# A change to a kernel

A Trainium2 kernel in raw Bass for eight cores. Each change is traced through the code before it is run; then its result is given, and at the end why.

## The inputs

From the reference program:

~~~python
kernel_name = 'mk_perceiver_d1_seqx_r4_2c4d3d'
~~~

The reference program's inputs, by name, type and shape, before any split over the cores:

~~~text
x: float32 [32, 64, 256]
ctx_1024: float32 [32, 1601, 256]
fside_1x16xSxS2_0: float32 [1, 16, 64, 1601]
L0_xattn_wq: float32 [256, 16, 16]
L0_xattn_bq: float32 [16, 16]
L0_xattn_wk: float32 [256, 16, 16]
L0_xattn_bk: float32 [16, 16]
L0_xattn_wv: float32 [256, 16, 16]
L0_xattn_bv: float32 [16, 16]
L0_xattn_wo: float32 [16, 16, 256]
L0_xattn_bo: float32 [256]
L0_attn_Wq: float32 [256, 2048]
L0_attn_Wk: float32 [256, 256]
L0_attn_Wv: float32 [256, 256]
L0_attn_Wg: float32 [256, 96]
L0_attn_Wo: float32 [2048, 256]
L0_ffn_W_router: float32 [256, 8]
L0_ffn_b_router: float32 [8]
L0_ffn_W1: float32 [8, 256, 1024]
L0_ffn_b1: float32 [8, 1024]
L0_ffn_W2: float32 [8, 1024, 256]
L0_ffn_b2: float32 [8, 256]
~~~

## The kernel

This version passes the check below. Parts that the changes do not touch are left out, as marked.

~~~python
from contextlib import ExitStack
import numpy as np
import concourse.bass as bass
from concourse import mybir
F32 = mybir.dt.float32
F32R = mybir.dt.float32r
ALU = mybir.AluOpType
ACT = mybir.ActivationFunctionType
AX = mybir.AxisListType
P = 128
NCORES = 8
B_ALL, LQ, D = 32, 64, 256
B = B_ALL // NCORES
S = 1601
TOK = B * LQ
NT = TOK // P
KC = D // P
# ... lines 18 to 20 left out
H, HD = 16, 16
NPAIR = H // 2
QH, NQ = 4, H // 4
PR = 2 * HD
SR = 3 * PR
NU = B * NQ
# ... lines 27 to 29 left out
NCOL = len(COLS)
ST = -(-S // P)
LAST = S - (ST - 1) * P
TB = -(-ST // 2)
PIECES = 2 * NCOL
PARTS = [(k, slice(*of)) for of in ((0, HALVES[1][0]), (HALVES[1][0], SP)) for k in range(KC)]
NEAR = {0: [3, 4], 1: [5], 2: [6], 3: [7]}
FAR = {5: [0, 1], 6: [2]}
EXP_AT = {1: (0, 0), 2: (0, 1), 4: (1, 0), 5: (1, 1)}
C_AT = {(0, 3): 0, (0, 6): 1, (1, 0): 2, (1, 1): 3}
PROJECTIONS = [("k", 0, j) for j in range(NCOL)] + [("v", f) for f in range(TB)] + [("k", 1, j) for j in range(NCOL)]
PROJECT_AT = dict(zip([(1, f) for f in range(2, 2 + NCOL)] + [(2, f) for f in range(TB)] + [(3, f) for f in range(NCOL)], PROJECTIONS))
# ... lines 42 to 44 left out
SUMS_AT, FOLD_AT, CT_AT = 1, 3, 5
NH, KV, DH = 32, 4, 64
GH = NH // KV
QC = NH * DH // P
CH = GH // 2
UNITS = NT * KV
# ... lines 51 to 53 left out
FILL_AT = {(1, 2): (0, 0), (1, 3): (0, 1), (1, 4): (1, 0), (1, 5): (1, 1), (1, 6): (2, 1), (2, 0): (3, 0), (2, 1): (3, 1),
           (2, 2): (4, 0), (2, 3): (4, 1), (3, 5): (5, 0), (3, 6): (5, 1), (NQ, 0): (6, 0), (NQ, 1): (6, 1)}
KEEP_AT = {(1, 4): 0, (1, 6): 1, (2, 0): 2, (2, 2): 3, (2, 4): 4, (NQ, 0): 5, (NQ, 2): 6}
GATES_AT, MASK_AT = (2, 1), (1, 5)
FIRST_SCORES_AT, FIRST_TOPS_AT = {(2, 4): 0, (2, 6): 1, (NQ, 2): 2}, {(2, 6): 0, (3, 1): 1, (NQ, 2): 2}
FIRST_EXPS_AT = {(3, 0): [(0, 0)], (3, 1): [(0, 1)], (3, 3): [(1, 0)], (3, 5): [(1, 1)], (NQ, 2): [(2, 0), (2, 1)]}
FIRST_SCALE_AT = {(3, 4): (0,), (3, 5): (1,)}
FIRST_TURN_AT, FIRST_TURNED_AT = {(NQ, 0): 0, (NQ, 1): 1}, {(NQ, 1): [0, 1]}
FIRST = 2
IN_HALVES = (UNITS - 2, UNITS - 1)
FILL_AFTER = {1: [0, 1], 2: [2, 3, 4], 3: [5, 6]}
PROJECTED = max(FILL_AFTER) + 1
FIRST_SUMS_AT, FIRST_NORM_AT, TURN_FIRST_AT, KEEP_FIRST_AT = KV + 2, KV + 3, KV + 4, KV + 5
SUM_STEPS = 2
LN = 3
MASKED = -1.0e30
NE, FF = 8, 1024
# ... lines 71 to 73 left out
class Region:
    def __init__(self, at, end):
        self.at, self.end = at, end
# ... lines 77 to 81 left out
def rows_of(t):
    return P if t < ST - 1 else LAST
def layer_norm(dve, nc, x_all, stats, mv, std, xn, chain, std_ready):
    for j in range(NT):
        nc.vector.bn_stats(stats[:, j, :], x_all[:, j, :]).then_inc(chain, 1)
    for j in range(NT):
        dve.wait_ge(chain, j + 1)
        nc.vector.bn_aggr(mv[:, j, :], stats[:, j, :]).then_inc(chain, 1)
    dve.wait_ge(chain, 2 * NT)
    nc.vector.tensor_scalar(std[:, :], mv[:, :, 1], EPS, None, ALU.add).then_inc(chain, 1)
    dve.wait_ge(std_ready, 1)
    for j in range(NT):
        last = nc.vector.tensor_scalar(xn[:, j, :], x_all[:, j, :], mv[:, j, 0:1], std[:, j:j + 1],
                                       ALU.subtract, ALU.mult)
    return last
def layer_norm_root(pool, nc, std, minus_half, chain, std_ready):
    pool.wait_ge(chain, 2 * NT + 1)
    nc.gpsimd.tensor_tensor(std[:, :], std[:, :], minus_half[:, :], ALU.pow).then_inc(std_ready, 1)
def cross_attention(nc, dram, sb, bank, sem, keep):
    ident, heads, x_all, bo_x = keep.ident, keep.heads, keep.x_all, keep.bo_x
    early, scored, late = keep.early, keep.scored, keep.late
    pair = lambda where, name, shape: [sb(where, name + part, shape, F32R) for part in ("_high", "_low")]
    cT_high = sb(early, "cT_high", [P, KC, SP], F32R)
    low_at = early.at
    cT = [cT_high, sb(early, "cT_low", [P, KC, SP], F32R)]
# ... lines 107 to 112 stand in the diff
    bias = sb(scored, "bias", [P, NPAIR, S])
# ... lines 114 to 120 stand in the diff
    raw_out = [sb(late, f"raw_out{r}", [P, 2, LQ]) for r in range(2)]
    by_query = sb(late, "by_query", [P, NPAIR, HD])
    fold, pairmask = sb(late, "fold", [P, QH, HD]), sb(late, "pairmask", [P, 2, LQ])
    bk, bv, bq = sb(late, "bk", [P, KC]), sb(late, "bv", [P, 2]), sb(late, "bq", [P, KC])
    top = [sb(late, f"top{r}", [P, 2, NCOL]) for r in range(2)]
    neg_max = [sb(late, f"neg_max{r}", [P, 2]) for r in range(2)]
    total = [sb(late, f"total{r}", [P, 2, 2]) for r in range(2)]
    inverse = [sb(late, f"inverse{r}", [P, 2]) for r in range(2)]
    stats, mv, std = sb(late, "q_stats", [P, NT, 6]), sb(late, "q_mv", [P, NT, 2]), sb(late, "q_std", [P, NT])
    wq, rows_q = sb(keep.starting, "wq", [P, KC, D]), sb(keep.starting, "rows_q", [P, KC, TOK])
    xn, xnT = sb(keep.starting, "q_xn", [P, NT, D]), sb(keep.starting, "q_xnT", [P, KC, TOK])
    score_bank, turn_bank, proj_bank, out_bank = bank[0:2], bank[2:4], bank[4:6], bank[6:8]
    wk_loaded, wv_loaded, x_loaded, wq_loaded = sem("wk_loaded"), sem("wv_loaded"), sem("x_loaded"), sem("wq_loaded")
    ident_loaded, bk_loaded, q_loaded, bo_loaded = sem("ident_loaded"), sem("bk_loaded"), sem("q_loaded"), sem("bo_loaded")
    late_loaded, bias_loaded = sem("late_loaded"), [sem(f"bias_loaded{a}") for a in range(NQ)]
    w_step, bq_ready = sem("w_step"), sem("bq_ready")
    half_ready, chain, std_ready, normed = sem("half_ready"), sem("q_chain"), sem("q_std_ready"), sem("q_normed")
    xT_filled, xT_kept, q_filled, q_kept = sem("q_xT_filled"), sem("q_xT_kept"), sem("q_filled"), sem("q_kept")
    q_stacked = [sem(f"q_stacked{a}") for a in range(2)]
    c_loaded, c_high, c_ready = [sem(f"c_loaded{i}") for i in range(2 * KC)], sem("c_high"), sem("c_ready")
    qs_high, raw_ready, qs_ready = sem("qs_high"), sem("raw_ready"), sem("qs_ready")
    p_filled, k_high, p_kept = sem("c_projected"), sem("k_high"), sem("c_projection_kept")
    stacked = [[sem(f"stacked{r}_{i}") for i in range(2)] for r in range(2)]
    s_filled, s_read = sem("s_filled"), sem("s_read")
    max_ready, exp_done = sem("max_ready"), sem("exp_done")
    sums_step, sums_taken = sem("sums_step"), sem("sums_taken")
    t_filled = [sem(f"t_filled{r}") for r in range(2)]
    t_kept = [sem(f"t_kept{r}") for r in range(2)]
    t_used = [sem(f"t_used{r}") for r in range(2)]
    out_filled, out_read, folded, scaled = sem("out_filled"), sem("out_read"), sem("folded"), sem("scaled")
    ct_turned, ct_ready = sem("ct_turned"), sem("ct_ready")
    ONE, TWO = 1, 2
    STACK_PARTS = 3
    FULL = 16 * STACK_PARTS
# ... lines 155 to 160 stand in the diff
        return b * len(PROJECTIONS) + PROJECTIONS.index(event)
    def projected(b, event):
        return before_projection(b, event) + 1
    def bank_of(b, event):
        return proj_bank[before_projection(b, event) % 2]
    def before_group(a, f):
        return (a, f - 1) if f else (a - 1, TB - 1)
    def after(b, a):
        return (b, a + 1) if a + 1 < NQ else (b + 1, 0)
    def unit(b, a):
        return b * NQ + a
    def tiles_of(f):
        return range(2 * f, min(2 * f + 2, ST))
    def sync(sp, meanwhile):
        chunked = lambda ap: ap.rearrange("(k p) n -> p k n", p=P)
        def load_context(b):
            if b:
                sp.wait_ge(p_filled, len(PROJECTIONS) * b)
            for i, (k, cols) in enumerate(PARTS):
                sp.dma_start(raw_c[:, k, cols], dram["ctxT"][b, k, :, cols]).then_inc(c_loaded[i], 16)
        def stack_keys(u, i):
            b, a = u // NQ, u % NQ
            sp.wait_ge(p_kept, projected(b, ("k", a // 2, NCOL - 1)))
# ... lines 184 to 186 left out
            for n, part in enumerate((KT[0], KT[0], KT[1])):
# ... lines 188 to 198 left out
        sp.dma_start(raw_wk[:, :, :], chunked(dram["wk"])).then_inc(wk_loaded, 16)
# ... lines 200 to 212 left out
        for u in range(2, NU):
            if u % NQ == 2 and u // NQ + 1 < B:
                load_context(u // NQ + 1)
# ... lines 216 to 219 left out
            meanwhile(sp, u)
    def gpsimd(pool):
        def context_low(b, i):
            if b and i == 0:
                pool.wait_ge(qs_ready, 2 * unit(b, 0))
# ... lines 225 to 228 left out
        def stack_queries(b, a):
            r, u = a % 2, unit(b, a)
            low = slice(PR, 2 * PR)
            q = lambda rows, i: queries[rows, 2 * a + i:2 * a + i + 1, b * LQ:(b + 1) * LQ].to_broadcast([rows.stop - rows.start, 2, LQ])
# ... lines 233 to 261 left out
        for b in range(B):
            stack_queries(b, 2)
            stack_queries(b, 3)
            if b + 1 < B:
                for i in range(2 * KC):
                    context_low(b + 1, i)
            if b + 1 < B:
                stack_queries(b + 1, 0)
                stack_queries(b + 1, 1)
    def tensor(pe, meanwhile):
        def three(to, left, right):
            todo = [(k, x, y) for k in range(KC) for x, y in ((0, 0), (0, 1), (1, 0))]
            for i, (k, x, y) in enumerate(todo):
                last = nc.tensor.matmul(to, left(k, x), right(k, y), start=(i == 0), stop=(i == len(todo) - 1))
            return last
        def project(b, event):
            n = before_projection(b, event)
            if event in (PROJECTIONS[0], PROJECTIONS[NCOL // 2]):
                pe.wait_ge(c_ready, 2 * KC * b + KC * (1 + PROJECTIONS.index(event) // 2))
            if n >= 2:
                pe.wait_ge(p_kept, n - 1)
            to = bank_of(b, event)
            if event[0] == "k":
                c, (at, n) = event[1], COLS[event[2]]
                last = three(to[:, 0:n], lambda k, x: wk[x][:, k, c * P:(c + 1) * P], lambda k, y: cT[y][:, k, at:at + n])
            else:
                for t in tiles_of(event[1]):
                    n = rows_of(t)
                    last = three(to[0:n, (t % 2) * D:(t % 2 + 1) * D],
                                 lambda k, x: cT[x][:, k, t * P:t * P + n], lambda k, y: wv[y][:, k, :])
            last.then_inc(p_filled, 1)
        def project_queries(c):
            for k in range(KC):
                last = nc.tensor.matmul(turn_bank[c][:, 0:TOK], wq[:, k, c * P:(c + 1) * P], xnT[:, k, :], start=(k == 0), stop=(k == KC - 1))
            last.then_inc(q_filled, 1)
        def piece(b, a, m):
            u = unit(b, a)
            i, (at, n) = m // NCOL, COLS[m % NCOL]
            if m == 0:
                pe.wait_ge(qs_ready, 2 * u + 2)
            if m % NCOL == 0:
                pe.wait_ge(stacked[u % 2][i], FULL * (u // 2 + 1))
            pe.wait_ge(s_read, PIECES * u + m - 1 + TWO)
            nc.tensor.matmul(score_bank[m % 2][:, 0:n], QS[u % 2][0:SR, i, :, :], stack[0:SR, u % 2, i, at:at + n],
                             start=True, stop=True).then_inc(s_filled, 1)
        def turn(b, a, f):
            u = unit(b, a)
            r, before = turn_of(b, a, f)
            if f == 0:
                pe.wait_ge(exp_done, 4 * u + 3)
            if f == SECOND_AT:
                pe.wait_ge(exp_done, 4 * u + 4)
            pe.wait_ge(t_kept[r], before + ONE)
            for t in tiles_of(f):
                n = rows_of(t)
                for i in range(2):
                    last = nc.tensor.transpose(turn_bank[r][0:n, (t % 2) * D + i * P:(t % 2) * D + (i + 1) * P],
                                               probs[a % 2][:, i, t * P:t * P + n], ident[:, :])
            last.then_inc(t_filled[r], 1)
        def weigh(b, a, f):
            r, before = turn_of(b, a, f)
            if a == 0:
                pe.wait_ge(p_kept, projected(b, ("v", f)))
            if f == 0:
                u = unit(b, a)
                pe.wait_ge(scaled, u - 1 + TWO)
                if a % 2:
                    pe.wait_ge(ct_ready, b + ONE)
            pe.wait_ge(t_kept[r], before + 1 + ONE)
            for t in tiles_of(f):
                n = rows_of(t)
# ... lines 333 to 339 stand in the diff
            for h in range(QH):
                last = nc.tensor.matmul(out_bank[a % 2][(h % 2) * LQ:(h % 2 + 1) * LQ, D + (h // 2) * HD:D + (h // 2 + 1) * HD],
                                        raw_out[a % 2][:, h % 2, :], fold[:, h, :], start=True, stop=True)
            last.then_inc(folded, 1)
# ... lines 344 to 369 stand in the diff
        for r in range(2):
            pe.sem_inc(t_kept[r], ONE)
        pe.wait_ge(ident_loaded, 16)
        pe.wait_ge(normed, 1)
        for k in range(KC):
            for j in range(NT):
                last = nc.tensor.transpose(out_bank[0][:, k * TOK + j * P:k * TOK + (j + 1) * P], xn[:, j, k * P:(k + 1) * P], ident[:, :])
        last.then_inc(xT_filled, 1)
        pe.wait_ge(wq_loaded, 16)
        pe.wait_ge(xT_kept, 1)
        project_queries(0)
        project_queries(1)
        pe.wait_ge(w_step, 2)
        for event in PROJECTIONS[:NCOL]:
            project(0, event)
        pe.wait_ge(w_step, 4)
        for f, event in enumerate(PROJECTIONS[NCOL:]):
            project(0, event)
            for m in FIRST_AT.get(f, []):
                piece(0, 0, m)
        pe.wait_ge(q_kept, KC)
        far = sum(FAR.values(), [])
        for m in far[:2]:
            piece(0, 1, m)
        turn(0, 0, 0)
# ... lines 395 to 402 stand in the diff
        turn_heads(B - 1)
        meanwhile(pe, NQ, 2)
    def keep_turned(eng, copy, b, a, f):
# ... lines 406 to 414 stand in the diff
            act.wait_ge(c_loaded[i], 16 * (b + 1))
            nc.scalar.copy(cT[0][:, k, cols], raw_c[:, k, cols]).then_inc(c_high, 1)
        def keep_k(b, c, j):
            at, n = COLS[j]
            if j == 0:
                for r in range(2):
                    for i in range(2):
                        if b or c:
                            act.wait_ge(stacked[r][i], FULL * (KC * b + c))
            act.wait_ge(p_filled, projected(b, ("k", c, j)))
            nc.scalar.activation(KT[0][:, at:at + n], bank_of(b, ("k", c, j))[:, 0:n], ACT.Identity,
                                 bias=bk[:, c:c + 1]).then_inc(k_high, 1)
        def keep_queries(c):
            act.wait_ge(q_filled, c + 1)
            nc.scalar.activation(rows_q[:, c, :], turn_bank[c][:, 0:TOK], ACT.Identity,
                                 bias=bq[:, c:c + 1], scale=float(HD) ** -0.5).then_inc(q_kept, 1)
        def exponentials(b, a, i, half):
            u, r = unit(b, a), a % 2
            at, to = HALVES[half]
            act.wait_ge(max_ready, 2 * u + i + 1)
            if i == 0 and half == 0:
                act.wait_ge(sums_taken, u - 1 + TWO)
            nc.scalar.activation(probs[r][:, i, at:to], probs[r][:, i, at:to], ACT.Exp, bias=neg_max[r][:, i:i + 1],
                                 accum_out=total[r][:, i, half:half + 1]).then_inc(exp_done, 1)
        def keep_product(b, a):
            u = unit(b, a)
            r, before = turn_of(b, a, TB - 1)
            act.wait_ge(t_used[r], before + 1)
            act.wait_ge(folded, u - 1 + TWO)
            nc.scalar.copy(raw_out[a % 2][:, :, :], out_bank[a % 2][:, 0:2 * LQ].rearrange("p (h q) -> p h q", h=2))\
                .then_inc(out_read, 1)
        def step(b, a):
            u = unit(b, a)
            for f in range(TB):
                if f + 1 < TB and f % 2:
                    keep_turned(act, nc.scalar.copy, b, a, f + 1)
                elif f + 1 == TB and u + 1 < NU:
                    keep_turned(act, nc.scalar.copy, *after(b, a), 0)
                if f == 0 and u:
                    keep_product((u - 1) // NQ, (u - 1) % NQ)
                if u + 1 < NU and f in EXP_AT:
                    exponentials(*after(b, a), *EXP_AT[f])
                if b + 1 < B and (a, f) in C_AT:
                    context_high(b + 1, C_AT[a, f])
                if b + 1 < B and PROJECT_AT.get((a, f), "v")[0] == "k":
                    keep_k(b + 1, *PROJECT_AT[a, f][1:])
                if b + 1 == B:
                    meanwhile(act, a, f)
# ... lines 463 to 469 left out
        nc.scalar.copy(xnT[:, :, :], out_bank[0][:, :].rearrange("p (k t) -> p k t", k=KC)).then_inc(xT_kept, 1)
# ... lines 471 to 478 left out
        for f, event in enumerate(PROJECTIONS[NCOL:]):
            if event[0] == "k":
                keep_k(0, *event[1:])
            for i, half in FIRST_EXP_AT.get(f, []):
                exponentials(0, 0, i, half)
        keep_turned(act, nc.scalar.copy, 0, 0, 0)
        for u in range(NU):
            step(u // NQ, u % NQ)
        keep_product(B - 1, NQ - 1)
        meanwhile(act, NQ, 1)
        meanwhile(act, NQ, 2)
    def vector(dve, meanwhile):
# ... lines 491 to 495 left out
        def keep_v(b, f):
            dve.wait_ge(p_filled, projected(b, ("v", f)))
# ... lines 498 to 505 left out
        def logits(b, a, m):
            u, r = unit(b, a), a % 2
# ... lines 508 to 512 left out
            if m == 0 and u >= 2:
                slot, before = turn_of(*divmod(u - 2, NQ), TB - 1)
                dve.wait_ge(t_filled[slot], before + 1)
# ... lines 516 to 523 left out
        def invert_sums(b, a):
            u, r = unit(b, a), a % 2
# ... lines 526 to 530 left out
        def scale_heads(b, a):
            u, r = unit(b, a), a % 2
# ... lines 533 to 539 left out
        def keep_heads(b):
            dve.wait_ge(ct_turned, b + 1)
            nc.vector.tensor_tensor(heads[:, :, b * LQ:(b + 1) * LQ], out_bank[1][:, 384:512].rearrange("p (h q) -> p h q", h=2),
                                    bv[:, :].rearrange("p (h x) -> p h x", x=1).to_broadcast([P, 2, LQ]), ALU.add).then_inc(ct_ready, 1)
        def step(b, a):
            u = unit(b, a)
            for f in range(TB):
                if f + 1 < TB and f % 2 == 0:
                    keep_turned(dve, nc.vector.tensor_copy, b, a, f + 1)
                for m in NEAR.get(f, []) if u + 1 < NU else []:
                    logits(*after(b, a), m)
                for m in FAR.get(f, []) if u + 2 < NU else []:
                    logits(*after(*after(b, a)), m)
                if f == SUMS_AT:
                    invert_sums(b, a)
                if f == FOLD_AT + 1 and u:
                    scale_heads((u - 1) // NQ, (u - 1) % NQ)
                if f == CT_AT + 1 and u and a == 0:
                    keep_heads(b - 1)
                if b + 1 < B and before_group(a, f) in PROJECT_AT:
                    keep_projected(b + 1, PROJECT_AT[before_group(a, f)])
                if b + 1 == B:
                    meanwhile(dve, a, f)
# ... lines 563 to 571 left out
        split_weights(wk, raw_wk, wk_loaded, 16, 0)
        for i in range(2 * KC - 1):
            k, cols = PARTS[i]
            dve.wait_ge(c_high, i + 1)
            nc.vector.tensor_tensor(cT[1][:, k, cols], raw_c[:, k, cols], cT[0][:, k, cols].bitcast(F32),
                                    ALU.subtract).then_inc(c_ready, 1)
        split_weights(wv, raw_wv, wv_loaded, 16, 2)
        for j in range(NCOL):
            keep_k(0, 0, j)
        for f, event in enumerate(PROJECTIONS[NCOL:]):
            keep_projected(0, event)
            for m in FIRST_AT.get(f, []):
                logits(0, 0, m)
        for m in sum(FAR.values(), []):
            logits(0, 1, m)
        dve.wait_ge(late_loaded, 2 * 16)
        for u in range(NU):
            step(u // NQ, u % NQ)
        meanwhile(dve, NQ, 0)
        scale_heads(B - 1, NQ - 1)
        keep_heads(B - 1)
        meanwhile(dve, NQ, 2)
    done = {"heads": (ct_ready, B + ONE), "projected": (p_filled, len(PROJECTIONS) * B), "kept": (p_kept, len(PROJECTIONS) * B), "queries": (qs_ready, 2 * NU), "scored": (s_read, PIECES * NU + TWO),
            "stacked": [(stacked[r][i], FULL * NU // 2) for r in range(2) for i in range(2)]}
    return Phase(sync, gpsimd, tensor, scalar, vector, done)
def gated_attention(nc, dram, sb, bank, sem, keep, cross):
# ... lines 598 to 604 stand in the diff
    xnT = [sb(where[j], f"a_xnT{j}", [P, KC, P]) for j in range(NT)]
    xn_twice = [sb(where[j], f"xn_twice{j}", [P, KC, 2, 2, LQ]) for j in range(NT)]
    KB = [sb(where[j], f"a_KB{j}", [P, KV, 2, 2, LQ]) for j in range(NT)]
    VB = [sb(where[j], f"a_VB{j}", [P, 2, KV, 2, DH]) for j in range(NT)]
    QT = [sb((stacked, scored)[j], f"a_QT{j}", [P, QC, P]) for j in range(NT)]
    raw_causal, causal = sb(stacked, "raw_causal", [P, GH * LQ]), sb(stacked, "causal", [P, GH * LQ], F32R)
    A = [sb(scored, f"A{r}", [P, GH, LQ]) for r in range(RING)]
    AT = [sb(scored, f"AT{r}", [P, CH, 2, LQ]) for r in range(2)]
    OT = [sb(scored, f"OT{r}", [P, CH, 2, LQ]) for r in range(2)]
    ident_r, at_last = sb(always, "ident_r", [P, P], F32R), sb(always, "at_last", [P, 1])
    stats = [sb(always, f"a_stats{j}", [P, 6]) for j in range(NT)]
    mv, std = [sb(always, f"a_mv{j}", [P, 2]) for j in range(NT)], [sb(always, f"a_std{j}", [P, 1]) for j in range(NT)]
    neg_top = [sb(always, f"a_neg_top{r}", [P, GH]) for r in range(RING)]
    total = [sb(always, f"a_total{r}", [P, GH]) for r in range(RING)]
    gate = [sb(always, f"gate{j}", [P, NH * 3]) for j in range(NT)]
    gate_near, gate_mean = sb(always, "gate_near", [P, NT, NH]), sb(always, "gate_mean", [P, NT, NH])
    score_bank, turn_bank, fill_bank, out_bank, h_bank, wo_bank = bank[0:2], bank[2:4], bank[4:6], bank[6], bank[7], bank[7]
    FILLS = [("k", 0), ("q", 0), ("g", 0), ("v", 0), ("q", 1), ("q", 2), ("q", 3)]
    ON_ACT = {("k", 0), ("g", 0), ("q", 1), ("q", 3)}
    w_loaded, wq_loaded, late_loaded = sem("a_w_loaded"), sem("a_wq_loaded"), sem("a_late_loaded")
    wo_x_loaded, wo_loaded, mask_ready, zeroed = sem("wo_x_loaded"), sem("wo_loaded"), sem("mask_ready"), sem("a_zeroed")
    h_filled, h_added = sem("h_filled"), sem("h_added")
# ... lines 627 to 633 left out
    t_filled, t_kept, o_filled, o_kept = sem("a_t_filled"), sem("a_t_kept"), sem("o_filled"), sem("o_kept")
# ... lines 635 to 637 left out
    def wait_kept(eng, j, n):
        on_act = FILLS[n] in ON_ACT
        eng.wait_ge(kept_act if on_act else kept_dve, kept_before(j, n + 1, on_act))
    def fill_at(j, n):
        return fill_bank[(j * len(FILLS) + n) % 2]
    def meanwhile_sync(sp, u):
        chunked = lambda ap: ap.rearrange("(k p) n -> p k n", p=P)
        if u == NU - 3:
            sp.wait_ge(*cross["projected"])
            sp.dma_start(wo_x[:, :, :], chunked(dram["wo_x"])).then_inc(wo_x_loaded, 16)
            sp.dma_start(wk[:, :, :], chunked(dram["a_wk"])).then_inc(w_loaded, 16)
# ... lines 649 to 651 left out
        if u == NU - 1:
# ... lines 653 to 661 left out
    def twice(pool, j):
        pool.wait_ge(xT_kept, j + 1)
        for half in range(2):
            last = nc.gpsimd.tensor_copy(xn_twice[j][:, :, :, half, :], xnT[j][:, :, :].rearrange("p k (b s) -> p k b s", s=LQ))
        last.then_inc(twice_ready, 1)
    def gpsimd(pool):
        pool.wait_ge(*cross["projected"])
# ... lines 669 to 676 left out
    def heads_out(pe, j):
# ... lines 678 to 680 left out
        to = fill_bank[0] if j == 0 else h_bank
        for k in range(KC):
            last = nc.tensor.matmul(to[:, 0:D], CT[:, k, j * P:(j + 1) * P], wo_x[:, k, :], start=(k == 0), stop=(k == KC - 1))
# ... lines 684 to 686 left out
        to = fill_bank[1] if j == 0 else h_bank
# ... lines 688 to 690 left out
    def project(pe, j, n, part):
        kind, i = FILLS[n]
        to = fill_at(j, n)
        if part == 0:
            if n == 0:
                pe.wait_ge(xT_kept, j + 1)
                pe.wait_ge(w_loaded, 3 * 16)
            if (kind, i) == ("q", 0):
                pe.wait_ge(wq_loaded, 16)
            if kind == "v":
                pe.wait_ge(twice_ready, j + 1)
            if n >= 2:
                wait_kept(pe, j, n - 2)
            elif j:
                wait_kept(pe, j - 1, n - 2 + len(FILLS))
        if kind == "q" or kind == "k":
            w = wq if kind == "q" else wk
            for c in range(2 * part, 2 * part + 2):
                for k in range(KC):
                    last = nc.tensor.matmul(to[:, c * P:(c + 1) * P], w[:, k, (CH * i + c) * P:(CH * i + c + 1) * P], xnT[j][:, k, :],
                                            start=(k == 0), stop=(k == KC - 1))
        elif kind == "v":
            for k in range(KC):
                last = nc.tensor.matmul(to[:, part * D:(part + 1) * D], xn_twice[j][:, k, part, :, :], wv[:, k, :],
                                        start=(k == 0), stop=(k == KC - 1))
        elif part == 1:
            for k in range(KC):
                last = nc.tensor.matmul(to[:, 0:NH * 3], xnT[j][:, k, :], wg[:, k, :], start=(k == 0), stop=(k == KC - 1))
        if part == 1:
            last.then_inc(p_filled, 1)
    def scores(pe, m):
        j, kv = m // KV, m % KV
# ... lines 723 to 730 left out
        to = score_bank[m % 2]
        nc.tensor.matmul(to[:, :], ident_r[:, :], causal[:, :], start=True, stop=False, skip_group_check=True)
        for c in range(CH):
            for half in range(2):
                last = nc.tensor.matmul(to[half * LQ:(half + 1) * LQ, c * P:(c + 1) * P],
                                        QT[j][:, kv * CH + c, half * LQ:(half + 1) * LQ], KB[j][:, kv, half, :, :],
                                        start=False, stop=True, skip_group_check=True)
        last.then_inc(s_filled, 1)
    def turn(pe, m):
        if m >= 2:
            pe.wait_ge(t_kept, m - 1)
        for c in range(CH):
            if m in IN_HALVES and c == 0:
                pe.wait_ge(A_half, IN_HALVES.index(m) + 1)
            elif c == (CH // 2 if m in IN_HALVES else 0):
                pe.wait_ge(A_ready, m + 1)
            last = nc.tensor.transpose(turn_bank[m % 2][:, c * P:(c + 1) * P], A[m % RING][:, 2 * c:2 * c + 2, :], ident[:, :])
        last.then_inc(t_filled, 1)
    def weigh(pe, m):
        j, kv = m // KV, m % KV
        if kv == 0:
            wait_kept(pe, j, FILLS.index(("v", 0)))
        pe.wait_ge(t_kept, m + 1)
        if m:
            pe.wait_ge(o_kept, m)
        for half in range(2):
            last = nc.tensor.matmul(out_bank[:, half * CH * LQ:(half + 1) * CH * LQ],
                                    VB[j][:, half, kv, :, :], AT[m % 2][:, :, half, :], start=True, stop=True)
        last.then_inc(o_filled, 1)
    def gated_out(pe, m):
        j, kv = m // KV, m % KV
# ... lines 762 to 764 left out
        elif kv == 0:
            pe.wait_ge(w_added, j)
        for c in range(CH):
            last = nc.tensor.matmul(wo_bank[:, 0:D], OT[m % 2][:, c, :, :], wo[:, kv * CH + c, :],
                                    start=(kv == 0 and c == 0), stop=(kv == KV - 1 and c == CH - 1))
        last.then_inc(w_filled, 1)
    def meanwhile_tensor(pe, a, f):
# ... lines 772 to 775 left out
        if (a, f) in FILL_AT:
            project(pe, 0, *FILL_AT[a, f])
        if (a, f) in FIRST_SCORES_AT:
            scores(pe, FIRST_SCORES_AT[a, f])
        if (a, f) in FIRST_TURN_AT:
            turn(pe, FIRST_TURN_AT[a, f])
    def tensor(pe, meanwhile):
        pe.wait_ge(*cross["heads"])
        heads_out(pe, 1)
        for n in range(1, UNITS + 2):
            if PROJECTED <= n and n + 2 < UNITS:
                scores(pe, n + 2)
            if FIRST <= n < UNITS:
                turn(pe, n)
            if n <= UNITS:
                weigh(pe, n - 1)
# ... lines 792 to 797 left out
            for i in FILL_AFTER.get(n, []):
                for part in range(2):
                    project(pe, 1, i, part)
            meanwhile(pe, n)
    def keep_projection(eng, j, n, copy):
        kind, i = FILLS[n]
        src = fill_at(j, n)
        eng.wait_ge(p_filled, j * len(FILLS) + n + 1)
        if kind == "q":
            if (j, i) == (0, 0):
                for done, count in cross["stacked"]:
                    eng.wait_ge(done, count)
            return copy(QT[j][:, CH * i:CH * (i + 1), :], src[:, :].rearrange("p (c t) -> p c t", c=CH), float(DH) ** -0.5)
        eng.wait_ge(zeroed, 2 * (j + 1))
        for half in range(2):
            rows = slice(half * DH, (half + 1) * DH)
            if kind == "k":
                last = copy(KB[j][rows, :, :, half, :], src[rows, :].rearrange("p (v b s) -> p v b s", v=KV, b=2), 1.0)
            else:
                last = copy(VB[j][rows, :, :, half, :], src[rows, :].rearrange("p (b v d) -> p b v d", b=2, v=KV), 1.0)
# ... lines 818 to 843 left out
    def keep_normed(act, j):
        act.wait_ge(xT_filled, j + 1)
        nc.scalar.copy(xnT[j][:, :, :], (fill_bank[1] if j == 0 else h_bank)[:, D:2 * D].rearrange("p (k t) -> p k t", k=KC)).then_inc(xT_kept, 1)
# ... lines 847 to 863 left out
    def exponentials(act, m, part):
# ... lines 865 to 869 left out
        for h in range(part * CH, (part + 1) * CH):
            last = nc.scalar.activation(A[r][:, h, :], score_bank[m % 2][:, h * LQ:(h + 1) * LQ], ACT.Exp,
# ... lines 872 to 874 left out
        elif m in IN_HALVES:
            last.then_inc(exp_half, 1)
    def scale(dve, m, part=None):
        r, j, kv = m % RING, m // KV, m % KV
        heads_from, n = ((part or 0) * CH, GH if part is None else CH)
        before = SUM_STEPS * (m + len([u for u in IN_HALVES if u < m]) + (part or 0))
# ... lines 881 to 886 left out
        dve.wait_ge(sum_step, before + 1)
# ... lines 888 to 890 left out
        dve.wait_ge(sum_step, before + SUM_STEPS)
# ... lines 892 to 898 left out
    def keep_turned(act, m):
# ... lines 900 to 902 left out
        nc.scalar.copy(AT[m % 2][:, :, :, :], turn_bank[m % 2][:, :].rearrange("p (c b t) -> p c b t", c=CH, b=2)).then_inc(t_kept, 1)
    def keep_out(act, m):
# ... lines 905 to 907 left out
        nc.scalar.copy(OT[m % 2][:, :, :, :].rearrange("p c b t -> p b c t"),
                       out_bank[:, :].rearrange("p (b c t) -> p b c t", b=2, c=CH)).then_inc(o_kept, 1)
    def add_out(dve, j):
        dve.wait_ge(w_filled, KV * (j + 1))
# ... lines 912 to 929 left out
    def vector(dve, meanwhile):
        norm_sums(dve, 1)
        norm(dve, 1)
        for n in range(1, UNITS + 2):
            if n + 1 < UNITS:
                if n + 1 == KV:
# ... lines 936 to 941 left out
                elif n + 1 == IN_HALVES[1]:
# ... lines 943 to 946 left out
            for i in FILL_AFTER.get(n, []):
                if FILLS[i] not in ON_ACT:
                    keep_on_vector(dve, 1, i)
            if n == KV + 1:
                add_out(dve, 0)
            meanwhile(dve, n)
        add_out(dve, 1)
    def meanwhile_scalar(act, a, f):
# ... lines 955 to 958 left out
        for m in FIRST_TURNED_AT.get((a, f), []):
            keep_turned(act, m)
        for m, part in FIRST_EXPS_AT.get((a, f), []):
            exponentials(act, m, part)
    def scalar(act, meanwhile):
        for n in range(1, UNITS + 2):
# ... lines 965 to 975 left out
            for i in FILL_AFTER.get(n, []):
                if FILLS[i] in ON_ACT:
                    keep_on_scalar(act, 1, i)
            meanwhile(act, n)
    meanwhile = Phase(meanwhile_sync, None, meanwhile_tensor, meanwhile_scalar, meanwhile_vector)
    return Phase(None, gpsimd, tensor, scalar, vector, {"added": (w_added, NT), "first_tile": (o_filled, KV)}), meanwhile
def experts(nc, dram, out, sb, bank, sem, keep, cross, gated):
    pair = lambda where, name, shape: [sb(where, name + part, shape, F32R) for part in ("_high", "_low")]
# ... lines 984 to 994 left out
    place = sb(small, "place", [P, NT, NE], mybir.dt.uint32)
    placef = sb(small, "placef", [P, NT, NE])
    first, second = sb(small, "first", [P, NT, NE]), sb(small, "second", [P, NT, NE])
    total, share = sb(small, "f_total", [P, NT]), sb(small, "share", [P, NE * NT])
    beside = keep.scored_again
    xn, xnT = sb(beside, "f_xn", [P, NT, D]), sb(beside, "f_xnT", [P, KC, TOK])
    allT = pair(beside, "allT", [P, KC, TOK])
    h_raw = [sb(rest, f"h_raw{r}", [P, 2, TOK]) for r in range(RAW_H)]
    h_whole = sb(Region(rest.at, rest.end), "h_whole", [P, FC, TOK])
    hT = [pair(rest, f"hT{r}", [P, FC, TOK]) for r in range(2)]
    up_bank, down_bank, turn_bank, route_bank = bank[0:4], bank[4:6], bank[4:6], bank[6]
# ... lines 1006 to 1022 left out
    def sync(sp):
        def load_weights(e, n):
            if e == 2:
                sp.wait_ge(*((down_filled, NT) if n else (up_filled, UPB)))
            elif e > 2:
# ... lines 1028 to 1048 left out
    def weights_low(eng, engine, e, n):
        w = ws[n][e % 2]
        eng.wait_ge(w_high[n], e)
# ... lines 1052 to 1066 left out
    turned = lambda j, k: turn_bank[(j + k) % 2][:, j * TOK:j * TOK + P]
# ... lines 1068 to 1072 left out
    def keep_whole(act, j):
        for k in range(KC):
            act.wait_ge(xT_filled, KC * j + k + 1)
            nc.scalar.copy(of_tile(xnT, j, k), turned(j, k)).then_inc(xT_kept, 1)
    def keep_high(act, j):
        for k in range(KC):
            nc.scalar.copy(of_tile(allT[0], j, k), turned(j, k)).then_inc(xT_high, 1)
# ... lines 1080 to 1083 left out
    def meanwhile_tensor(pe, n):
        if n == TURN_FIRST_AT:
            turn_normed(pe, 0)
    def meanwhile_scalar(act, n):
        if n == KEEP_FIRST_AT:
            keep_whole(act, 0)
            keep_high(act, 0)
            weights_high(act, nc.scalar.copy, 1, 0)
# ... lines 1092 to 1108 left out
    def tensor(pe):
# ... lines 1110 to 1125 left out
        def three(to, left, right, n_k):
            todo = [(k, x, y) for k in range(n_k) for x, y in ((0, 0), (0, 1), (1, 0))]
            for i, (k, x, y) in enumerate(todo):
# ... lines 1129 to 1150 left out
        def down(e):
# ... lines 1152 to 1157 left out
            for j in range(NT):
                for f in range(FC):
                    if e == NE - 1 and j == 0 and f % 2 == 0:
                        pe.wait_ge(h_kept, UPB * (e - 1) + f // 2 + 1)
                    for i, (x, y) in enumerate(((0, 0), (0, 1), (1, 0))):
# ... lines 1163 to 1172 left out
    def weights_high(eng, copy, e, n):
        eng.wait_ge(raw_loaded[n][e % 2], 16 * (e // 2 + 1))
        if e > 2:
            eng.wait_ge(*((down_filled, NT * (e - 1)) if n else (up_filled, UPB * (e - 1))))
        copy(ws[n][e % 2][0][:, :, :], raws[n][e % 2][:, :, :]).then_inc(w_high[n], 1)
    def scalar(act):
# ... lines 1179 to 1204 left out
        weights_high(act, nc.scalar.copy, 2, 0)
        for e in range(1, NE):
            relu(e)
            if e + 2 < NE:
                weights_high(act, nc.scalar.copy, e + 2, 0)
    def shares(dve):
# ... lines 1211 to 1218 left out
        for t in range(NT):
            nc.vector.max_index(place[:, t, :], best[:, t, :], logit[:, t, :]).then_inc(r_step, 1)
        at = 1 + 2 * NT
        dve.wait_ge(r_step, at)
        nc.vector.tensor_tensor(logit[:, :, :], logit[:, :, :], best[:, :, 0:1].to_broadcast([P, NT, NE]), ALU.subtract).then_inc(r_step, 1)
        nc.vector.tensor_copy(placef[:, :, :], place[:, :, :]).then_inc(r_step, 1)
        dve.wait_ge(r_step, at + 2)
        ids = which[:, :].rearrange("p (a e) -> p a e", a=1).to_broadcast([P, NT, NE])
        nc.vector.tensor_tensor(first[:, :, :], ids, placef[:, :, 0:1].to_broadcast([P, NT, NE]), ALU.is_equal).then_inc(r_step, 1)
        nc.vector.tensor_tensor(second[:, :, :], ids, placef[:, :, 1:2].to_broadcast([P, NT, NE]), ALU.is_equal).then_inc(r_step, 1)
        dve.wait_ge(r_step, at + 4)
        nc.vector.tensor_tensor(first[:, :, :], first[:, :, :], second[:, :, :], ALU.add).then_inc(r_step, 1)
        dve.wait_ge(r_step, at + 5)
        dve.wait_ge(r_exp, 1)
        nc.vector.tensor_tensor(first[:, :, :], first[:, :, :], logit[:, :, :], ALU.mult).then_inc(r_step, 1)
        dve.wait_ge(r_step, at + 6)
        nc.vector.tensor_reduce(total[:, :], first[:, :, :], AX.X, ALU.add).then_inc(r_step, 1)
# ... lines 1236 to 1238 left out
        nc.vector.tensor_tensor(share[:, :].rearrange("p (e t) -> p e t", e=NE), first[:, :, :].rearrange("p t e -> p e t"),
# ... lines 1240 to 1279 left out
def build_program(nc, dram, out):
    with ExitStack() as ctx:
        SIZE = nc.sbuf_bytes_remaining() if callable(nc.sbuf_bytes_remaining) else nc.sbuf_bytes_remaining
        SIZE = SIZE // 128 * 128 - 256
        arena = ctx.enter_context(nc.sbuf_tensor("arena", [P, SIZE // 4], F32))
        base = nc.sbuf_base - SIZE
        def region(at, size):
            return Region(at, at + size)
        def sb(where, name, shape, dt=F32):
            size = -(-4 * int(np.prod(shape[1:])) // 32) * 32
            assert where.at + size <= where.end, (name, where.at + size - where.end)
            tensor = nc.alloc_sbuf_tensor_at(name, shape, dt, offset=where.at)
            where.at += size
            return tensor
        EARLY, SCORED, WEIGHTS = 55296, 76992, 65536
        kept = region(base, 7168)
        early = region(kept.end, EARLY)
        scored = region(early.end, SCORED)
        late = region(scored.end, base + SIZE - scored.end)
        at = lambda r, skip=0: region(r.at + skip, r.end - r.at - skip)
        keep = Shared()
        keep.early, keep.scored, keep.late = early, scored, late
        keep.early_again, keep.scored_again = at(early), at(scored)
        keep.early_last, keep.scored_last, keep.late_again, keep.small = at(early), at(scored), at(late), at(late, WEIGHTS)
# ... lines 1304 to 1306 left out
        V1 = late.at + 4 * ST * D
        keep.starting = region(V1, 4 * ST * D)
        bank = [ctx.enter_context(nc.psum_tensor(f"bank{n}", [P, BANK], F32)) for n in range(8)]
        sem = lambda name: ctx.enter_context(nc.semaphore(name))
        keep.bo_added = sem("bo_added")
        cross = cross_attention(nc, dram, sb, bank, sem, keep)
        gated, meanwhile = gated_attention(nc, dram, sb, bank, sem, keep, cross.done)
# ... lines 1314 to 1316 left out
        def _(sp):
            cross.sync(sp, meanwhile.sync)
# ... lines 1319 to 1325 left out
        def _(pe):
            cross.tensor(pe, meanwhile.tensor)
# ... lines 1328 to 1330 left out
        def _(act):
            cross.scalar(act, meanwhile.scalar)
# ... lines 1333 to 1335 left out
        def _(dve):
            cross.vector(dve, meanwhile.vector)
# ... lines 1338 to 1340 left out
def laid_out(inputs):
# ... lines 1342 to 1345 left out
    query = np.arange(P) % LQ
    f = np.float32
    r = {
        "x": a["x"].reshape(B_ALL * LQ, D),
# ... lines 1350 to 1352 left out
        "wk": a["L0_xattn_wk"].reshape(D, D),
# ... lines 1354 to 1357 left out
        "wo_x": a["L0_xattn_wo"].reshape(NPAIR, 2, HD, D).transpose(1, 0, 2, 3).reshape(D, D),
        "bo_x": repeated(a["L0_xattn_bo"]),
        "a_wq": a["L0_attn_Wq"],
        "a_wk": np.repeat(a["L0_attn_Wk"].reshape(D, KV, 1, DH), 2, axis=2).reshape(D, KV * 2 * DH),
# ... lines 1362 to 1370 left out
        "fold": ((np.arange(P)[:, None, None] // HD % QH == np.arange(QH)[None, :, None])
                 & (np.arange(P)[:, None, None] % HD == np.arange(HD)[None, None, :])).astype(f),
        "ident": np.eye(P, dtype=f),
        "pairmask": np.repeat((rows[:, None] == np.arange(2)[None, :]).astype(f), LQ, axis=1).reshape(P, 2, LQ),
        "causal": np.tile(np.where(query[:, None] >= np.arange(LQ)[None, :], f(0), f(MASKED)), (1, GH)),
        "at_last": np.where(query == LQ - 1, f(1 / LQ), f(0))[:, None],
# ... lines 1377 to 1379 left out
def kernel(**inputs):
# ... lines 1381 to 1386 left out
    dram = {name: nc.dram_tensor("in_" + name, of_core(name, 0).shape, mybir.dt.from_np(v.dtype), kind="ExternalInput").ap()
# ... lines 1388 to 1392 left out
    return np.concatenate([r["out"].reshape(B, LQ, D) for r in result.results])
~~~

## The check

Each version is built for the chip and then run in the instruction-level simulator with its race detector on. The run must end, and the outputs must be finite and agree with the reference within bounds. A version can fail by a data race, a semaphore race, a deadlock, NaN or inf, wrong values, a read of memory that it has not written, or a refusal by the build. The simulator fills memory that was never written with NaN and refuses most reads of bytes that still belong to an earlier tile.

## Change 1, to the kernel above

~~~diff
--- before.py
+++ after.py
@@ -107,6 +107,7 @@
     raw_c = sb(Region(low_at, early.end), "raw_c", [P, KC, SP])
     wk, wv = pair(early, "wk", [P, KC, D]), pair(early, "wv", [P, KC, D])
     raw_wk, raw_wv = sb(early, "raw_wk", [P, KC, D]), sb(early, "raw_wv", [P, KC, D])
+    after_raw = Region(early.at - 4 * KC * D, early.at)
     keep.when_projected = Region(keep.early_again.at, early.at)
     KT = pair(early, "KT", [P, SP])
     keep.when_stacked, keep.always = Region(keep.when_projected.end, early.at), Region(early.at, early.end)
@@ -114,7 +115,7 @@
     stack = sb(scored, "stack", [P, 2, 2, SP], F32R)
     V = [sb(late, f"V{r}", [P, ST, D]) for r in range(2)]
     probs = [sb(late, f"probs{r}", [P, 2, S]) for r in range(2)]
-    PT = [sb(late, f"PT{r}", [P, 2, QH * LQ]) for r in range(2)]
+    PT = [sb(where, f"PT{r}", [P, 2, QH * LQ]) for r, where in enumerate((late, late, after_raw, late))]
     queries = sb(late, "queries", [P, NPAIR, TOK])
     QS = [sb(late, f"QS{r}", [P, 2, 2, LQ], F32R) for r in range(2)]
     raw_q = sb(late, "raw_q", [P, 2, 2, LQ])
@@ -155,6 +156,8 @@
     def turn_of(b, a, f):
         n = (b * NQ + a) * TB + f
         return n % 2, n // 2
+    def kept_turn(b, a, f):
+        return PT[((b * NQ + a) * TB + f) % 4]
     def k_before(b, c, j):
         return (b * KC + c) * NCOL + j
     def before_projection(b, event):
@@ -333,7 +336,7 @@
                 for i in range(2):
                     rows = slice((t % 2 * 2 + i) * PR, (t % 2 * 2 + i + 1) * PR)
                     last = nc.tensor.matmul(out_bank[a % 2][rows, 0:2 * LQ], V[b % 2][0:n, t, (2 * a + i) * PR:(2 * a + i + 1) * PR],
-                                            PT[r][0:n, t % 2, i * 2 * LQ:(i + 1) * 2 * LQ], start=(t < 2), stop=(t >= ST - 2))
+                                            kept_turn(b, a, f)[0:n, t % 2, i * 2 * LQ:(i + 1) * 2 * LQ], start=(t < 2), stop=(t >= ST - 2))
             last.then_inc(t_used[r], 1)
         def fold_heads(b, a):
             pe.wait_ge(out_read, unit(b, a) + 1)
@@ -344,26 +347,36 @@
         def turn_heads(b):
             pe.wait_ge(scaled, NQ * (b + 1) + TWO)
             nc.tensor.transpose(out_bank[1][:, 384:512], by_query[:, :, :], ident[:, :]).then_inc(ct_turned, 1)
-        def step(b, a):
+        def pieces_at(b, a, f):
             u = unit(b, a)
-            for f in range(TB):
-                for m in NEAR.get(f, []) if u + 1 < NU else []:
-                    piece(*after(b, a), m)
-                for m in FAR.get(f, []) if u + 2 < NU else []:
-                    piece(*after(*after(b, a)), m)
-                weigh(b, a, f)
-                if f + 2 < TB:
-                    turn(b, a, f + 2)
-                elif u + 1 < NU:
-                    turn(*after(b, a), f + 2 - TB)
-                if f == FOLD_AT and u:
-                    fold_heads((u - 1) // NQ, (u - 1) % NQ)
-                if f == CT_AT and u and a == 0:
-                    turn_heads(b - 1)
-                if b + 1 < B and (a, f) in PROJECT_AT:
-                    project(b + 1, PROJECT_AT[a, f])
-                if b + 1 == B:
-                    meanwhile(pe, a, f)
+            for m in NEAR.get(f, []) if u + 1 < NU else []:
+                piece(*after(b, a), m)
+            for m in FAR.get(f, []) if u + 2 < NU else []:
+                piece(*after(*after(b, a)), m)
+        def turn_ahead(b, a, f):
+            if f + 2 < TB:
+                turn(b, a, f + 2)
+            elif unit(b, a) + 1 < NU:
+                turn(*after(b, a), f + 2 - TB)
+        def beside(b, a, f):
+            u = unit(b, a)
+            if f == FOLD_AT and u:
+                fold_heads((u - 1) // NQ, (u - 1) % NQ)
+            if f == CT_AT and u and a == 0:
+                turn_heads(b - 1)
+            if b + 1 < B and (a, f) in PROJECT_AT:
+                project(b + 1, PROJECT_AT[a, f])
+            if b + 1 == B:
+                meanwhile(pe, a, f)
+        def two_steps(first, second):
+            pieces_at(*first)
+            turn_ahead(*first)
+            beside(*first)
+            pieces_at(*second)
+            weigh(*first)
+            weigh(*second)
+            turn_ahead(*second)
+            beside(*second)
         pe.sem_inc(s_read, TWO)
         pe.sem_inc(scaled, TWO)
         pe.sem_inc(ct_ready, ONE)
@@ -395,8 +408,9 @@
         turn(0, 0, 1)
         for m in far[2:]:
             piece(0, 1, m)
-        for u in range(NU):
-            step(u // NQ, u % NQ)
+        place = lambda n: (n // (NQ * TB), n // TB % NQ, n % TB)
+        for n in range(0, NU * TB, 2):
+            two_steps(place(n), place(n + 1))
         meanwhile(pe, NQ, 0)
         fold_heads(B - 1, NQ - 1)
         meanwhile(pe, NQ, 1)
@@ -406,9 +420,9 @@
         r, before = turn_of(b, a, f)
         n, m = rows_of(2 * f), len(tiles_of(f))
         eng.wait_ge(t_filled[r], before + 1)
-        if before:
-            eng.wait_ge(t_used[r], before)
-        copy(PT[r][0:n, 0:m, :], turn_bank[r][0:n, 0:m * D].rearrange("p (t c) -> p t c", t=m)).then_inc(t_kept[r], 1)
+        if before > 1:
+            eng.wait_ge(t_used[r], before - 1)
+        copy(kept_turn(b, a, f)[0:n, 0:m, :], turn_bank[r][0:n, 0:m * D].rearrange("p (t c) -> p t c", t=m)).then_inc(t_kept[r], 1)
     def scalar(act, meanwhile):
         def context_high(b, i):
             k, cols = PARTS[i]
@@ -598,7 +612,7 @@
     x_all, CT, ident = keep.x_all, keep.heads, keep.ident
     projected, stacked, always, scored = keep.when_projected, keep.when_stacked, keep.always, keep.scored_again
     where = [projected, scored]
-    wo_x, wk = sb(projected, "wo_x", [P, KC, D]), sb(projected, "a_wk", [P, KC, KV * 2 * DH])
+    wo_x, wk = sb(always, "wo_x", [P, KC, D]), sb(projected, "a_wk", [P, KC, KV * 2 * DH])
     wv, wg = sb(projected, "a_wv", [P, KC, KV * DH]), sb(projected, "a_wg", [P, KC, NH * 3])
     wq, wo = sb(projected, "a_wq", [P, KC, NH * DH]), sb(scored, "a_wo", [P, QC, D])
     xn = [sb(where[j], f"a_xn{j}", [P, D]) for j in range(NT)]
~~~

### Trace

1. The hunks in order.
 - Hunk 1 adds `after_raw`, the last 2048 bytes below `early.at`.
 - Hunk 2 makes four `PT` tensors: PT0, PT1 and PT3 in `late`, PT2 in `after_raw`.
 - Hunk 3 adds `kept_turn`, a ring of four by group number.
 - Hunk 4 makes `weigh` read `kept_turn`.
 - Hunk 5 splits the PE `step` into `pieces_at`, `turn_ahead`, `beside` and `two_steps`.
 - Hunk 6 loops over pairs of the NU*TB groups.
 - Hunk 7 changes the `t_used` wait and the destination in `keep_turned`.
 - Hunk 8 moves `wo_x` from `projected` to `always`.

2. What lies under PT2? `4 * KC * D` = 2048 bytes, and raw_wv [P, 2, 256] fp32 is 2048 bytes, allocated last, so PT2 lies exactly on raw_wv. Its first write is the copy of group 2, by ACT in step (0,0,1), after `t_filled[0]` >= 2. The last use of raw_wv is `split_weights(wv, raw_wv, wv_loaded, 16, 2)`. PE waits `w_step` >= 4 before the V projections, and turn(0,0,2) comes later on PE. DMA, DVE split, PE, ACT is therefore a chain of semaphores. Closed.

3. Does the gated phase overwrite PT2 while it is live (last read at group 110)? SP is left out, but SCORED 76992 less bias 51232 leaves 25760 = 16*SP at most, so 1601 <= SP <= 1610. With SP about 1602, each cT is 12832 bytes. cT pair 25664, wk and wv pairs 8192, raw 4096: `projected` ends at 37952 and PT2 starts at 35904. The gated tensors there are now a_wk 4096, a_wv 2048, a_wg 768, a_wq 16384, xn 1024, xnT 1024, xn_twice 2048, KB 4096 and VB 4096, in total 35584. That is 320 bytes below PT2. Keeping wo_x there would have reached 37632, inside PT2, which explains the last hunk. Closed.

4. Does `always` hold wo_x? KT takes 12864, so `always` starts at 50816 and has 4480 bytes. Contents: wo_x 2048, ident_r 512, at_last 32, stats, mv and std 192, gates 768, near and mean 512, in total 4064, plus 64*RING. RING is left out; any value up to 6 fits. At SP 1610 `always` still has 4288 bytes, enough for a RING of 3. Nothing printed in cross attention uses those bytes, and the load of wo_x still waits on `cross["projected"]`. Its readers, `heads_out`, wait on lines not printed that this diff does not touch.

5. Does `late` hold a third PT? V 26624, probs 25664, PT 6144, queries 8192, QS 2048, raw_q 1024, raw_out 1024, by_query 512, fold 256, pairmask 512, bk, bv and bq 96, top, neg_max, total and inverse 256, stats, mv and std 128: 72480 bytes. The Trainium skill's SBUF page gives 224 KiB less 16 KiB of scratch, 212992; SIZE = 212736; less 139456 leaves 73280. So 800 bytes remain, if the allocator offers the full 212992. Four in `late` would be 74528, too many. `keep.starting` is fixed from `late.at`, over V1, and does not move.

6. Is the ring of four guarded? Group n uses r = n%2, before = n//2, slot n%4. Groups 0 to 3 have before <= 1 and need fresh slots: no wait. Group 4 has before 2 and waits `t_used[0]` >= 1, which is weigh(0), its slot's reader. Group 5 waits `t_used[1]` >= 1, weigh(1). Group 57 (before 28) waits `t_used[1]` >= 27, whose 27th increment is group 53. Group 111 waits >= 54, group 107. Each is n-4. The slot readers use the same `kept_turn(b, a, f)`, and group f=6 writes and reads 65 rows of one tile. Closed.

7. Is the PSUM turn bank still guarded, now that turn(n+2) comes before weigh(n)? turn(n+2) waits `t_kept[r]` >= before+ONE, with before of n+2, i.e. copy n has finished reading the bank. weigh(n) reads PT n%4, while copy n+2 goes to slot (n+2)%4. weigh(n) waits for copy n by its count. `t_kept` is raised by ACT and DVE in turn: can its increments race? Copy n+2 waits `t_filled` of turn(n+2), which waited on copy n, so the increments on one semaphore form one chain. Closed.

8. Does the new order of pairs deadlock? For even n, PE runs pieces(n), turn(n+2), beside(n), pieces(n+1), weigh(n), weigh(n+1), turn(n+3), beside(n+1). 112 groups divide into 56 pairs; the last is (3,3,5),(3,3,6), whose `turn_ahead` calls both issue nothing.
 - pieces(n+1): a piece needs the logits two earlier. At f=1, m=5 needs logits 3, in DVE step f=0. At f=6, m=2 needs logits 0 of step f=5. At f=0, m=4 needs logits 2 of the former f=6. All lie in DVE step n or earlier.
 - DVE step n starts at most with copy n+1, which needs turn(n+1), issued in the former pair, and weigh(n-3), also earlier. logits m=0 needs turn (.,.,6), issued at f=4, before f=5.
 - turn(n+2) needs copy n, done in engine step n-1. With f=0 it needs the third exponential, ACT step f=4; SECOND_AT is left out, but even f=1 would need only ACT step f=5.

9. Does the straddling pair close? Pair (6,7): (0,0,6) then (0,1,0). ACT step 7 runs copies and then `keep_product(0)`, waiting weigh(6). PE before weigh(6) has pieces(6), turn(8), beside(6), pieces(7). Turn 8 needs copy 6 from ACT step 5; pieces(7) need DVE logits of steps 5 and 6. None needs ACT past that product. weigh(7) with a=1 waits `ct_ready` >= b+ONE: for b=1 the equivalent group 35 has turn_heads in beside(33), a former pair, and keep_heads in DVE step 34, which needs piece 34 only. Closed.

10. Can `beside(n)`, now ahead of weigh(n), depend on weigh(n)? fold_heads at f=3 waits `out_read` from ACT step f=0, hence on the former unit's weigh. project(1, first) is at group 9, odd, so after its weigh; 28 groups per batch keep this parity. Other projections wait for copies two projections back. Copy n+1 needs only weigh(n-3), `keep_product` in step n only weigh(n-1). So anything in engine step n is reachable before weigh(n).

11. The last batch: scores(0) at (2,4) is group 102, and the last cross pieces were at (2,3). Fill 3 at group 98 waits fill 1's copy from step 97. Fill 4 at group 100 waits step 98, whose product needs weigh(97), a former pair. Lines 772 to 775 are left out, but step 10 covers any dependence on the same engine step. The gated turns start at (NQ,0), after every weigh has waited for its copy.

12. Did anything rely on the dropped, tighter wait? V[(b+1)%2] is written from unit (b,2) on, group 28b+14 or later. By then DVE copies have waited for a weigh near 28b+10, past the last read of batch b-1 at 28b-1. out_bank order stays with `scaled`, `folded` and `ct_ready`. Accumulation in each out_bank quadrant keeps t order, as the weighs stay in group order; the skill's TensorE page states that matmuls start and complete in program order. Operand types are unchanged.

13. Nothing fails in the printed lines. The riskiest access is PT2 on raw_wv under the gated tensors, closed by the total 35584 against 35904 and by `pe.wait_ge(w_step, 4)`. What remains uncertain is the 800-byte margin in `late`, RING, and the experts' overlays that are left out. The forecast is a pass.

Verdict before the run: it passes the check (chance of passing: 87 in 100).

### Result

The version passed the check. It also gave the right result on a Trainium2 chip.

## Why change 1 passed

A near version read memory that it had not written, or went out of bounds:

~~~text
RuntimeError: Attempt to read data for sbuf tensor PT2_73 (id: 31) accessed memory that's potentially conflicting with
  - a_VB0_116 (line 1305, 
~~~

From that version to this one:

~~~diff
--- before.py
+++ after.py
@@ -613,5 +613,5 @@
     projected, stacked, always, scored = keep.when_projected, keep.when_stacked, keep.always, keep.scored_again
     where = [projected, scored]
-    wo_x, wk = sb(projected, "wo_x", [P, KC, D]), sb(projected, "a_wk", [P, KC, KV * 2 * DH])
+    wo_x, wk = sb(always, "wo_x", [P, KC, D]), sb(projected, "a_wk", [P, KC, KV * 2 * DH])
     wv, wg = sb(projected, "a_wv", [P, KC, KV * DH]), sb(projected, "a_wg", [P, KC, NH * 3])
     wq, wo = sb(projected, "a_wq", [P, KC, NH * DH]), sb(scored, "a_wo", [P, QC, D])
~~~

The riskiest point is where `PT2` lies. `after_raw` is the last 2048 bytes below `early.at`, exactly over `raw_wv`. The gated phase reuses the same region as `projected`, starting at offset 0 of early. With SP about 1602 that region is 25664 + 8192 + 4096 = 37952 bytes, so `PT2` spans 35904 to 37952. It is live until the weigh of group 110. Gated data fills the region earlier, once `cross["projected"]` is met.

The line that keeps them apart is `wo_x, wk = sb(always, "wo_x", ...)`. Without `wo_x`, the `projected` tensors end at 35584, 320 bytes below `PT2`. The near version left `wo_x` there. That moved every later tensor up by 2048, so `a_VB0` spanned 33536 to 37632 and covered 1728 bytes of `PT2`. Its message names that pair: a read of `PT2_73` conflicting with `a_VB0_116`. No other gated tensor reached `PT2`, since `a_VB0` is the last one allocated there.

The deciding rule comes from the code's address arithmetic, and the message confirms it: the bytes that two tensors placed at overlapping addresses share must not be live in both together. On the early side, `pe.wait_ge(w_step, 4)` puts the last read of `raw_wv` before the first copy into `PT2`. The run on the chip also gave the right result.

The trace in hindsight. The forecast was right. Step 3 decided it: 35584 against 35904, and 37632 with `wo_x` left in `projected`, which is what the near run showed. One detail of step 9 is false: ACT runs no copy in step 7, because `if f + 1 < TB and f % 2` is false at f=0 and the copy of group 8 belongs to DVE. `keep_product(0)` therefore comes first there, and the step's conclusion is unchanged.

Recounted and found to hold: 4064 bytes plus 64 per RING slot in `always`; 72480 bytes used in `late`; waits of n-4 in the ring of four (group 57 on 53, group 111 on 107).

The result settles the doubts about whether `late` has room, RING and the overlays of the experts. Steps 3, 4, 5, 8, 11 and 13 rested partly on left-out lines or an assumed allocator size, and each said so. Step 2 also rested on the left-out body of `split_weights`, which it did not say.

To carry over. When a buffer is placed over dead scratch in a region that a later phase reuses, add up that phase's allocations in bytes against the buffer's start. Where the two overlap, check that the later phase's first write cannot come before the buffer's last read.
